# A change to a kernel

A Trainium2 kernel in raw Bass. Each change is traced through the code before it is run; then its result is given, and at the end why.

## The inputs

From the reference program:

~~~python
kernel_name = 'mk_cond_resid_d4_seqx_r2_8e0f27'
~~~

The reference program's inputs, by name, type and shape:

~~~text
x: float32 [4, 1024, 512]
cond_1024: float32 [4, 512]
L0_cond_Wx: float32 [512, 512]
L0_cond_Wh: float32 [512, 512]
L0_cond_b: float32 [512]
L1_cond_conv_b: float32 [512]
L1_cond_Wp: float32 [512, 128]
L1_cond_bp: float32 [128]
L1_cond_Ws: float32 [512, 64]
L1_cond_bs: float32 [64]
L1_cond_A_log: float32 [64]
L1_cond_dt_log: float32 [64]
L1_cond_Wo: float32 [64, 512]
L1_cond_bo: float32 [512]
L2_cond_Wx: float32 [512, 2048]
L2_cond_Wh: float32 [512, 2048]
L2_cond_b: float32 [2048]
L3_cond_base_layer: float32 [512, 512]
L3_cond_w1: float32 [512, 512]
L3_cond_b1: float32 [512]
L3_cond_w2: float32 [512, 8192]
L3_cond_b2: float32 [8192]
L3_cond_ln_g: float32 [512]
L3_cond_ln_b: float32 [512]
~~~

## The kernel

This version passes the check below. Parts that the changes do not touch are left out, as marked.

~~~python
import numpy as np
import concourse.bass as bass
from concourse import mybir
from contextlib import ExitStack
F32 = mybir.dt.float32
F16 = mybir.dt.float16
U32 = mybir.dt.uint32
ALU = mybir.AluOpType
ACT = mybir.ActivationFunctionType
AX = mybir.AxisListType
RMAX = bass.bass_isa.ReduceOp.max
P = 128
NB, T, D = 4, 1024, 512
CT = 32
NCH = T // CT
TOK = NB * CT
KB = D // P
QC = 32
NQ = P // QC
G = 4
GB = G * KB
NS = 64
TAPS = 4
RANK = 8
LN_EPS = 1e-5
H_SCALE = 4096.0
R_SCALE = 8192.0
NH = 2
HB = KB // NH
HG = G * HB
HW = HG * QC
RW = KB * QC
LO = 16
XS = 2 * LO
PIECES = [(a, a + 4) for a in range(0, CT, 4)]
W2C = 2048
W2G = 2 * D * RANK // W2C
W2N = W2G * KB
WQ = W2C // NQ
DP = WQ // RANK
W2BUFS = 3
VROWS = 56
XT_STEP = 4
HALO_STEP = 14
OUT_STEPS = [5, 11, 28, 29]
OUT_FREE_STEP = 8
SSM_MMS = [("u", TAPS - 1, b) for b in range(KB)] + [(c, k, b) for c in "BC" for k in range(TAPS) for b in range(KB)]
SSM_CUTS = [0, 9, 18, 27, 36]
EXP_STEP = 2
SERIES_STEP = 3
CT_STEP = 5
L0_STEPS = [6, 7, 8, 10]
X1_STEP = 6
WO_STEP = 9
X2_STEP = 10
HOLD_STEPS = [30, 31]
HS = CT * NB // 2
HT = HS // 2
LOG1P = (1.9999999998028126, 0.66666679307440023, 0.39998690902876916, 0.28620722106320493, 0.21393250697162652, 0.24413067815745709)
ARRIVE_STEP = 20
L2_STEP = 12
W1_STEP = 9
GELU_STEP = 10
W2_STEPS = [11, 12, 13, 14, 15, 16, 17, 18, 19, 20, 21, 23, 24, 25, 27, 28]
LMAX_STEP = 7
LMAX_W = 1024
LMAX_N = KB * G * D // LMAX_W
LSCALE_STEP = LMAX_STEP + LMAX_N
LSPLIT_STEP = LSCALE_STEP + 3
H0_STEPS = [LSPLIT_STEP + G * (k + 1) for k in range(KB)]
WPK_STEP = 3
CB_STEP = 5
AB_EXP_STEP = 1
SSM_PREP_STEP = AB_EXP_STEP + 1
EXP_TABLE_STEP = GELU_STEP + 2
GATE_SCALE_STEP = CT - 2
BASE_STEP = CT + 4
LAYER_STEPS = [CT + s for s in [5, 10, 11, 11] + list(range(12, 28)) + [28] * 3 + [29] * 3 + [30] * 3 + [31] * 3]
LAYER_W = D // 2
LAYER_ALT = 6
FIRST_HOLD = 6
assert len(LAYER_STEPS) == NB * KB * D // LAYER_W and len(W2_STEPS) == W2N
def chunk_work(i):
    return dict(rnn=0 <= i < NCH, l0=i >= 0 and i + 1 < NCH, l0_after=i >= 0 and i + 2 < NCH, mid=1 <= i <= NCH,
                lstm=2 <= i <= NCH + 1, out=3 <= i <= NCH + 2)
FIRST_FULL, LAST_FULL = 4, NCH - 3
assert (LAST_FULL + 1 - FIRST_FULL) % 2 == 0
HEAD = list(range(0, FIRST_FULL))
TAIL = list(range(LAST_FULL + 1, NCH + 3))
def resid_stack_kernel(nc, x, cond, l0_Wx, l0_Wh, l0_b, conv_b, Wp, bp, Ws, bs, A_log, dt_log, Wo, bo,
                       l2_Wx, l2_Wh, l2_b, base, w1, b1, w2, b2, ln_g, ln_b, out):
    ctx = ExitStack()
    with ctx:
        def sb(name, shape, dt=F32):
            return ctx.enter_context(nc.sbuf_tensor(name, shape, dt))
        def pb(name):
            return ctx.enter_context(nc.psum_tensor(name, [P, 512], F32))
        def sem(name):
            return ctx.enter_context(nc.semaphore(name))
        stage = sb("stage", [P, 3 * 2048])
        def reuse(at):
            return stage[:, at * KB * TOK:(at + 1) * KB * TOK]
# ... lines 103 to 117 left out
        b_BC = sb("ssm_bias", [P, 2])
# ... lines 119 to 123 left out
        spt = sb("softplus_A_dt", [P, 2])
# ... lines 125 to 135 left out
        def hidden(v):
            return v.rearrange("p (b t n) -> p b t n", b=KB, t=CT)
        HALO = TAPS - 1
# ... lines 139 to 152 left out
        tr = [[sb(f"lstm_sums_{h}{e}", [P, HG, XS + NB]) for e in range(2)] for h in range(NH)]
        gate = [sb(f"lstm_gates_2c{h}", [P, G + 1, HB * NB]) for h in range(NH)]
        cell = [t[:, G, :] for t in gate]
        prod = [sb(f"lstm_ig_fc{h}", [P, 2, HB * NB]) for h in range(NH)]
        o_s = [sb(f"lstm_o_scaled{h}", [P, HB * NB]) for h in range(NH)]
        tc = [sb(f"lstm_tanh_c{h}", [P, HB * NB]) for h in range(NH)]
        zabs, zmax, ez, den, rden, sr, qr, bt, ct, drive, pol_a, pol_b, st_ = [
            stage[:, 3 * 512 + HS * q:3 * 512 + HS * (q + 1)] for q in range(13)]
        wpk = stage[:, 6 * 512:10 * 512].rearrange("p (k b c) -> p k b c", k=TAPS, b=KB)
        wo2 = stage[:, 10 * 512:11 * 512]
        y = stage[:, 11 * 512:11 * 512 + TOK].rearrange("p (t n) -> p t n", n=NB)
        states = st_.rearrange("p (t n) -> p t n", n=2)
        st0 = sb("state0", [P, 2])
        spw = sb("softplus_work", [P, 9, 2])
        whl32 = wxl
        xl_flat = [t[:, :, :, :].rearrange("p t g n -> p (t g n)") for t in xl]
        w1s = xl_flat[1].rearrange("p (k n) -> p k n", k=KB)
        w2s = [layer[:, q, :, :].rearrange("p k d -> p (k d)") for q in range(W2BUFS)]
        whr32 = layer[:, W2BUFS - 1, :, :]
        xw = xl_flat[0].rearrange("p (e r a d) -> p e r a d", e=2, r=RANK, d=DP)
        xab = sb("x_a", [RANK, NB, D])
        b2q = xl_flat[1].rearrange("p (g n) -> p g n", g=W2G)
        xbb = xl_flat[1][0:RANK, :].rearrange("p (n d) -> p n d", n=NB)
# ... lines 176 to 181 left out
        psL0, psL1, psR, psOut, psX, psS, psA, psB = [pb(n) for n in
            ("ps_lstm0", "ps_lstm1", "ps_rnn", "ps_out", "ps_x", "ps_ssm", "ps_lstm_in_a", "ps_lstm_in_b")]
        psL = (psL0, psL1)
        arg_r = psR[:, RW:RW + KB * NB].rearrange("p (g n) -> p g n", n=NB)
        arg = [psL0[:, HW + h * HG * NB:HW + (h + 1) * HG * NB].rearrange("p (g n) -> p g n", n=NB) for h in range(NH)]
        psI = (psA, psB)
        def layer_bank(v):
            return psX if v >= LAYER_ALT and v % 2 else psOut
        d_rnnw, d_rnnx, d_x0, d_rows, d_crow, d_lstmw, d_w1, d_wx, d_ssm, d_xab, d_base, d_b2 = [sem(n) for n in
            ("d_rnnw", "d_rnnx", "d_x0", "d_rows", "d_crow", "d_lstmw", "d_w1", "d_wx", "d_ssm", "d_xab", "d_base", "d_b2")]
        d_w2 = [sem(f"d_w2_{q}") for q in range(W2BUFS)]
        q_id, q_vec, q_cleared = [sem(n) for n in ("q_id", "vec_chain", "cleared")]
        (rows_mm, x0_mm, x0_t, xr0_mm, rmax, rmax_all, r_scaled, r_hi, r_split, rnn_h0_mm, ln_var, ln_std, ln_rows, ln_mm, ln_t,
         w1_mm, hm_t, hm_ready, w2_mm, xw_raw, xw_ready, lmax_s, lmax_all, l_scaled, l_src, l_hi, l_split, lstm_h0_mm, ab_exp,
         ssm_consts, layer_mm, layer_ready, wpk_ready, cb_mm, cb_ready, lmax_row, lmax_top) = [sem(n) for n in (
# ... lines 197 to 215 left out
        def rows(w):
            return w.rearrange("(k p) n -> p k n", p=P)
        def pipeline(eng, body):
            for i in range(NCH + 3):
                body(i, i % 2, i, chunk_work(i), chunk_work(i - 1))
        def next_chunk(eng, name):
            eng.wait_ge(go[name], 1)
            eng.sem_clear(go[name])
        @block.sync
        def _(sp):
            x_v = x.rearrange("n (i t) d -> i n t d", t=CT)
            out_v = out.rearrange("n (i t) d -> i n t d", t=CT)
            def load_w2(q):
                g, k = q // KB, q % KB
                sp.dma_start(w2s[q % W2BUFS], w2[P * k:P * (k + 1), W2C * g:W2C * (g + 1)]).then_inc(d_w2[q % W2BUFS], 16)
# ... lines 231 to 236 left out
            for h in range(2):
                sp.dma_start(wo2[NS * h:NS * (h + 1), :], Wo[:, :]).then_inc(d_ssm, 16)
            sp.dma_start(whl32[:, :, :], rows(l2_Wh)).then_inc(d_lstmw, 16)
            sp.dma_start(w1s, rows(w1)).then_inc(d_w1, 16)
            for q in range(W2BUFS - 1):
                load_w2(q)
            def body(i, par, known, w, p):
                S, S_last = sets[par], sets[1 - par]
                if known == 1:
                    sp.wait_ge(l_split, NH * KB * G)
                    sp.wait_ge(lstm_h0_mm, KB)
                    sp.dma_start(wxl[:, :, :], rows(l2_Wx)).then_inc(d_wx, 16)
                if w["l0_after"]:
                    sp.wait_ge(S["xT_mm"], 1)
                    sp.dma_start(xrow[:, :], x_v[i + 2]).then_inc(S["next_x_arrived"], 16)
                if known == 0:
                    sp.wait_ge(r_split, KB)
                    sp.wait_ge(rnn_h0_mm, 1)
                    sp.wait_ge(w1_mm, 1)
                    for q in range(NQ):
                        sp.dma_start(b2q[QC * q:QC * q + NB, :, :],
                                     b2.rearrange("(g q n) -> q g n", q=NQ, n=WQ)[q:q + 1].to_broadcast([NB, W2G, WQ])).then_inc(d_b2, 16)
                    for q in range(W2BUFS - 1, W2N):
                        if q >= W2BUFS:
                            sp.wait_ge(w2_mm, q - W2BUFS + 1)
                        load_w2(q)
                    sp.dma_start(baseI, rows(base)).then_inc(d_base, 16)
                    for e, dst in ((0, xab[:, :, :]), (1, xbb)):
                        sp.wait_ge(xw_ready, W2G // 2 * (e + 1))
                        for q in range(NQ):
                            for n in range(NB):
                                sp.dma_start(dst[:, n, :].rearrange("r (a q d) -> r a q d", q=NQ, d=DP)[:, :, q, :],
                                             xw[QC * q + n:QC * q + n + 1, e, :, :, :]).then_inc(d_xab, 16)
                if p["out"]:
                    sp.wait_ge(S_last["out_stored"], 16 * NB)
                sp.wait_ge(arrive, 4)
                sp.sem_clear(set_range[1 - par])
                sp.sem_clear(arrive)
                for e in go.values():
                    sp.sem_inc(e, 1)
                if w["out"]:
                    sp.wait_ge(S["out_ready"], 1)
                    for n in range(NB):
                        sp.dma_start(out_v[i - 3, n], orow[CT * n:CT * (n + 1), :]).then_inc(S["out_stored"], 16)
# ... lines 281 to 283 left out
        def _(pool):
            nc.gpsimd.memset(ident[:, :], 0.0).then_inc(q_id, 1)
            pool.wait_ge(q_id, 1)
            nc.gpsimd.affine_select(out=ident[:, :], in_=ident[:, :], compare_op=ALU.not_equal, fill=1.0, base=0,
                                    pattern=[[-1, P]], channel_multiplier=1).then_inc(q_id, 1)
            pool.wait_ge(q_id, 2)
            nc.gpsimd.memset(y, 0.0).then_inc(q_id, 1)
            pool.wait_ge(q_id, 3)
            pool.wait_ge(rmax, 1)
            nc.gpsimd.partition_all_reduce(wmaxa[:, 0:1], wmax[:, 0:1], P, RMAX).then_inc(rmax_all, 1)
            def body(_i, par, known, w, p):
                S, S_last = sets[par], sets[1 - par]
                n = [0]
                def step(ins):
                    n[0] += 1
                    ins.then_inc(S["pool_done"], 1)
                    pool.wait_ge(S["pool_done"], n[0])
                Q = nc.gpsimd
                def fill(s):
                    for h in range(NH):
                        if s >= 2:
                            pool.wait_ge(S[f"lstm_summed{h}"], s - 1)
                        elif p["lstm"]:
                            pool.wait_ge(S_last[f"lstm_summed{h}"], CT - 1 + s)
                        Q.tensor_copy(tr[h][s % 2][:, :, XS:XS + NB],
                                      xl[par][:, s, h * HG:(h + 1) * HG, :]).then_inc(S[f"lstm_in_ready{h}"], 1)
                def fill_rnn(s):
                    if s >= 2:
                        pool.wait_ge(S["rnn_summed"], s - 1)
                    else:
                        if p["rnn"]:
                            pool.wait_ge(S_last["rnn_summed"], CT - 1 + s)
                        if s == 0 and p["l0"]:
                            pool.wait_ge(S_last["l0_ready"], KB)
                        if s == 0 and known == 0:
                            pool.wait_ge(x0_t, 1 + KB)
                    Q.tensor_copy(tr_r[s % 2][:, :, XS:XS + NB], xr[par][:, :, s, :]).then_inc(S["rnn_x_filled"], 1)
                def x1_piece(a, z, par=par, S=S):
                    pool.wait_ge(S["rnn_tanh"], z)
                    Q.tensor_tensor(x1T[par][:, :, HALO + a:HALO + z, :], xT[par][:, :, a:z, :], hr[:, :, a:z, :], ALU.add
                                    ).then_inc(S["x1_ready"], 1)
                def x3_piece(a, z, par=par, S=S):
                    for h in range(NH):
                        pool.wait_ge(S[f"lstm_h_ready{h}"], z)
                    Q.tensor_tensor(x3s[par][:, :, a:z, :], x2s[par][:, :, a:z, :], hl[:, :, a:z, :], ALU.add
                                    ).then_inc(S["x3_ready"], 1)
# ... lines 330 to 369 left out
        def _(act):
# ... lines 371 to 379 left out
            act.dma_start(vrow[52:56, :], row(ln_b, P)).then_inc(d_rows, 16)
            act.dma_start(nrow[0:2, :], row(bp, NS)).then_inc(d_rows, 16)
            act.dma_start(nrow[2:3, :], row(bs, NS)).then_inc(d_rows, 16)
            act.dma_start(nrow[3:4, :], row(A_log, NS)).then_inc(d_rows, 16)
            act.dma_start(nrow[4:5, :], row(dt_log, NS)).then_inc(d_rows, 16)
            act.wait_ge(ln_var, 1)
            nc.scalar.activation(stat[:, 3:4], stat[:, 2:3], ACT.Sqrt).then_inc(ln_std, 1)
            act.wait_ge(x0_mm, 1)
            nc.scalar.activation(xT[0].rearrange("p b t n -> p b n t"),
                                 psX[:, :].rearrange("p (b n t) -> p b n t", b=KB, n=NB), ACT.Identity).then_inc(x0_t, 1)
            act.dma_start(xrow[:, :], x.rearrange("n (i t) d -> i n t d", t=CT)[1]).then_inc(x_arrived, 16)
            nc.scalar.activation(stat[:, 6:7], stat[:, 2:3], ACT.Tanh).then_inc(ln_std, 1)
            act.wait_ge(r_scaled, 1)
            for k in range(KB):
                nc.scalar.activation(whr[:, k, 0, :, :].rearrange("p j (b c) -> p j b c", b=KB),
                                     whr32[:, k, :].rearrange("p (b j c) -> p j b c", b=KB, c=QC),
                                     ACT.Identity, scale=wscale[:, 0:1]).then_inc(r_hi, 1)
            act.wait_ge(r_scaled, 2)
            for m in range(KB):
                act.wait_ge(xr0_mm, m // 2 + 1)
                nc.scalar.activation(xr[0][:, m, :, :], (psA, psB)[m // 2][:, TOK * m:TOK * (m + 1)].rearrange("p (t n) -> p t n", n=NB),
                                     ACT.Identity, bias=b_rsc[:, m:m + 1], scale=xscale_r[:, :]).then_inc(x0_t, 1)
            gate_scale = act.alloc_register("gate_scale")
            rnn_scale = act.alloc_register("rnn_scale")
            act.reg_load(rnn_scale, unscale[0:1, 0:1].bitcast(U32))
            A = nc.scalar
            def body(_i, par, known, w, p):
                S, S_last = sets[par], sets[1 - par]
                def hidden_layer():
                    act.wait_ge(hm_t, 1)
                    for m in range(KB):
                        A.activation(hmT[:, m, 0:NB], hm_arg[:, m, 0:NB], ACT.Gelu, bias=b1T[:, m:m + 1]).then_inc(hm_ready, 1)
                def low_rank_rows(g):
                    act.wait_ge(w2_mm, KB * (g + 1))
                    A.activation(xw[:, g // (W2G // 2), :, g % (W2G // 2), :],
                                 (psB, psOut)[g % 2][:, 0:WQ].rearrange("p (d r) -> p r d", r=RANK), ACT.Copy).then_inc(xw_raw, 1)
                def lstm_weights(u):
                    k, g = u // G, u % G
                    src = whl32[:, k, g * D:(g + 1) * D]
                    if u == 0:
                        act.wait_ge(l_scaled, 1)
                    A.activation(src, src, ACT.Identity, scale=lgate[:, g // (G - 1):g // (G - 1) + 1]).then_inc(l_src, 1)
                    act.wait_ge(l_src, u + 1)
                    for h in range(NH):
                        A.activation(whl[:, k, h, 0, :, g * HB * QC:(g + 1) * HB * QC].rearrange("p j (b c) -> p j b c", b=HB),
                                     src.rearrange("p (h b j c) -> p h j b c", h=NH, b=HB, j=NQ)[:, h], ACT.Copy).then_inc(l_hi, 1)
                def gates(h, s):
                    act.wait_ge(S[f"lstm_summed{h}"], s + 1)
                    A.activation(gate[h][:, 0:G, :].rearrange("p g q -> p (g q)"), psL0[:, HW + h * HG * NB:HW + (h + 1) * HG * NB],
                                 ACT.Tanh, scale=gate_scale).then_inc(S[f"lstm_gated{h}"], 1)
                def out_gate(h, s):
                    act.wait_ge(S[f"lstm_gated{h}"], s + 1)
                    A.activation(o_s[h][:, :], gate[h][:, 2, :], ACT.Copy, scale=H_SCALE, bias=H_SCALE)
                def tanh_cell(h, s):
                    act.wait_ge(S[f"lstm_cell{h}"], s + 1)
                    A.activation(tc[h][:, :], cell[h], ACT.Tanh, scale=0.5).then_inc(S[f"lstm_tanhc{h}"], 1)
                for s in range(CT):
                    if w["lstm"]:
                        gates(0, s)
                        out_gate(0, s)
                        gates(1, s)
                        tanh_cell(0, s)
# ... lines 442 to 445 left out
                    if w["rnn"]:
                        act.wait_ge(S["rnn_summed"], s + 1)
                        A.activation(hr[:, :, s, :], arg_r, ACT.Tanh, scale=rnn_scale).then_inc(S["rnn_tanh"], 1)
                    if s == ARRIVE_STEP:
                        act.sem_inc(arrive, 1)
                    if known in (0, 1) and LSPLIT_STEP <= CT * known + s < LSPLIT_STEP + KB * G:
                        lstm_weights(CT * known + s - LSPLIT_STEP)
                    if known == 0:
# ... lines 454 to 457 left out
                        if WPK_STEP <= s < WPK_STEP + TAPS * KB // 2:
                            if s == WPK_STEP:
                                act.wait_ge(d_ssm, 16 * 4)
                            for u in range(2 * (s - WPK_STEP), 2 * (s - WPK_STEP + 1)):
                                k, b = u // KB, u % KB
                                A.activation(wpk[:, k, b, :], wp[:, b, :], ACT.Copy, scale=condT[:, b, k:k + 1]).then_inc(wpk_ready, 1)
                        if s == AB_EXP_STEP:
                            A.activation(spw[:, 0, :], ab, ACT.Abs).then_inc(ab_exp, 1)
                            act.wait_ge(ab_exp, 1)
                            A.activation(spw[:, 1, :], spw[:, 0, :], ACT.Exp, scale=-1.0).then_inc(ab_exp, 1)
                        if s == EXP_TABLE_STEP:
                            A.activation(spw[:, 8, :], spw[:, 0, :], ACT.Exp, scale=-1.0)
                        if s == GATE_SCALE_STEP:
                            act.reg_load(gate_scale, unscale[0:1, 1:2].bitcast(U32))
                    if w["l0"]:
# ... lines 473 to 477 left out
                        if s - 1 in L0_STEPS:
                            m = L0_STEPS.index(s - 1)
                            act.wait_ge(S["l0_mm"], m + 1)
                            A.activation(xr[1 - par][:, m, :, :],
                                         (psA, psX if known == 0 else psB)[m % 2][:, TOK * m:TOK * (m + 1)].rearrange("p (t n) -> p t n", n=NB),
                                         ACT.Identity, bias=b_rsc[:, m:m + 1], scale=xscale_r[:, :]).then_inc(S["l0_ready"], 1)
                    if w["mid"]:
                        if s == EXP_STEP:
                            act.wait_ge(S["b_mm"], 1)
                            A.activation(zabs, psS[:, 0:HS], ACT.Abs, bias=b_BC[:, 0:1]).then_inc(S["act_done"], 1)
                            act.wait_ge(S["act_done"], 1)
                            A.activation(ez, zabs, ACT.Exp, scale=-1.0).then_inc(S["exp_ready"], 1)
                        if s == EXP_STEP + 1:
                            A.activation(zmax, psS[:, 0:HS], ACT.Relu, bias=b_BC[:, 0:1]).then_inc(S["exp_ready"], 1)
                        if s == CT_STEP:
                            act.wait_ge(S["c_mm"], 1)
                            A.activation(ct, psB[:, 0:HS], ACT.Tanh, bias=b_BC[:, 1:2]).then_inc(S["ct_ready"], 1)
                        if X2_STEP <= s < X2_STEP + 2:
                            act.wait_ge(S["wo_mm"], 1)
                            for b in range(2 * (s - X2_STEP), 2 * (s - X2_STEP + 1)):
                                A.activation(x2[:, b, :, :], psX[:, TOK * b:TOK * (b + 1)].rearrange("p (t n) -> p t n", n=NB),
                                             ACT.Identity, bias=b_out[:, b:b + 1]).then_inc(S["x2_ready"], 1)
                        if s == X2_STEP + 2:
                            act.wait_ge(S["x2_ready"], KB)
# ... lines 502 to 504 left out
                        if L2_STEP < s <= L2_STEP + GB:
# ... lines 506 to 509 left out
                            A.activation(xl[1 - par][:, :, h * HG + g * HB + hb, :],
                                         psI[b % 2][:, TOK * b:TOK * (b + 1)].rearrange("p (t n) -> p t n", n=NB), ACT.Identity,
                                         bias=b_lsc[:, h, g, hb:hb + 1],
                                         scale=xscale[:, g // (G - 1):g // (G - 1) + 1]).then_inc(S["l2_ready"], 1)
                    if p["out"] and s == OUT_FREE_STEP:
                        act.wait_ge(S_last["out_stored"], 16 * NB)
                    if w["out"] and s == OUT_STEPS[-1] + 1:
                        act.wait_ge(S["out_mm"], 1)
                        A.activation(orow[:, :], psOut[:, :], ACT.Copy, scale=0.5 / H_SCALE).then_inc(S["out_ready"], 1)
                next_chunk(act, "act")
            pipeline(act, body)
        @block.vector
        def _(vec):
            n = [0]
            def prep(ins, wait=True):
                n[0] += 1
                ins.then_inc(q_vec, 1)
                if wait:
                    vec.wait_ge(q_vec, n[0])
            V = nc.vector
            CLEAR = [hrs[:, :, :], hls[:, :, :], cell[0], cell[1], st0[:, :], x1T[0][:, :, :, :], psL0[:, :], psL1[:, :], psR[:, :],
# ... lines 531 to 540 left out
            prep(V.reduce_sum(stat[:, 4:5], lnq[:, :], axis=AX.X))
            V.tensor_scalar(stat[:, 2:3], stat[:, 4:5], 1.0 / D, LN_EPS, ALU.mult, ALU.add).then_inc(ln_var, 1)
            vec.wait_ge(d_rnnw, 16)
            V.tensor_reduce(wmax[:, 0:1], whr32.rearrange("p k n -> p (k n)"), AX.X, ALU.max, apply_absolute_value=True).then_inc(rmax, 1)
            def scales(e, hs):
                prep(V.tensor_scalar(wpow[:, e:e + 1], wmaxa[:, e:e + 1], 1e-18, None, ALU.max))
                prep(V.tensor_scalar(wpow[:, e:e + 1].bitcast(U32), wpow[:, e:e + 1].bitcast(U32), 0x7F800000, None, ALU.bitwise_and))
                prep(V.tensor_scalar(wscale[:, e:e + 1].bitcast(U32), wpow[:, e:e + 1].bitcast(U32), 0x7F800000, None, ALU.bitwise_xor))
                prep(V.tensor_scalar(wscale[:, e:e + 1], wscale[:, e:e + 1], 4096.0, None, ALU.mult), wait=False)
                prep(V.tensor_scalar(unscale[:, e:e + 1], wpow[:, e:e + 1], 0.5 / 4096.0 / hs, None, ALU.mult))
            vec.wait_ge(rows_mm, 3)
# ... lines 552 to 571 left out
            def prepare(r):
# ... lines 573 to 617 left out
                if SSM_PREP_STEP <= r < SSM_PREP_STEP + 4:
                    a_exp, a_max, a_den, a_s, a_q, a_0, a_1 = [spw[:, q, :] for q in range(1, 8)]
                    if r == SSM_PREP_STEP:
                        vec.wait_ge(ab_exp, 2)
                        prep(V.tensor_scalar(a_max, ab, 0.0, None, ALU.max), wait=False)
                        prep(V.tensor_scalar(a_den, a_exp, 2.0, None, ALU.add))
                        prep(V.reciprocal(a_den, a_den))
# ... lines 625 to 640 left out
                if r == BASE_STEP:
                    vec.wait_ge(d_base, 16)
                    vec.wait_ge(q_id, 2)
                    for b in range(KB):
                        d = baseI[:, b, P * b:P * (b + 1)]
                        prep(V.scalar_tensor_tensor(out=d, in0=ident[:, :], scalar=2.0, in1=d, op0=ALU.mult, op1=ALU.add), wait=(b == KB - 1))
                for v in [v for v, at in enumerate(LAYER_STEPS) if at == r]:
                    u, own = v // 2, slice(LAYER_W * (v % 2), LAYER_W * (v % 2 + 1))
                    vec.wait_ge(layer_mm, v + 1)
                    V.tensor_tensor(layer[:, u // KB, u % KB, own], layer_bank(v)[:, 0:LAYER_W], baseI[:, u % KB, own], ALU.add
                                    ).then_inc(layer_ready, 1)
            def body(_i, par, known, w, p):
                S, S_last = sets[par], sets[1 - par]
                n = [0]
                def mark(ins):
                    n[0] += 1
                    ins.then_inc(S["vec_done"], 1)
                    return n[0]
                def half(t, h):
                    return t[:, h * HB:(h + 1) * HB]
                def transpose(h, s):
                    if known == 2 and s == 0:
                        vec.wait_ge(lstm_h0_mm, KB)
                    vec.wait_ge(S[f"lstm_mm{h}"], s + 1)
                    return mark(V.transpose(tr[h][s % 2][:, :, 0:QC], psL[h][:, 0:HW].rearrange("p (g c) -> p g c", c=QC)))
                def reduce(h, s, at):
                    vec.wait_ge(S["vec_done"], at)
                    three = tr[h][s % 2][:, :, :].rearrange("p g (s n) -> p g s n", n=NB)[:, :, 0:XS // NB + 1:LO // NB, :]
                    V.tensor_reduce(arg[h], three.rearrange("p g s n -> p g n s"), AX.X, ALU.add
                                    ).then_inc(S[f"lstm_summed{h}"], 1)
                def products(h, s):
                    vec.wait_ge(S[f"lstm_gated{h}"], s + 1)
                    return mark(V.scalar_tensor_tensor(out=prod[h][:, :, :], in0=gate[h][:, 0:2, :], scalar=1.0,
                                                       in1=gate[h][:, G - 1:G + 1, :], op0=ALU.add, op1=ALU.mult))
                def new_cell(h, at):
                    vec.wait_ge(S["vec_done"], at)
                    V.scalar_tensor_tensor(out=cell[h], in0=prod[h][:, 1, :], scalar=0.5, in1=prod[h][:, 0, :],
                                           op0=ALU.mult, op1=ALU.add).then_inc(S[f"lstm_cell{h}"], 1)
                def next_x_filled(h, s):
                    if s + 1 < CT:
                        vec.wait_ge(S[f"lstm_in_ready{h}"], s + 2)
                def tanh_done(h, s):
                    vec.wait_ge(S[f"lstm_tanhc{h}"], s + 1)
                o3 = [t[:, :].rearrange("p (b n) -> p b n", b=HB) for t in o_s]
                t3 = [t[:, :].rearrange("p (b n) -> p b n", b=HB) for t in tc]
                def h_part(h, s):
                    return mark(V.tensor_tensor(half(hl, h)[:, :, s, :], o3[h], t3[h], ALU.mult))
                def hi_part(h):
                    return mark(V.tensor_tensor(half(hls, h)[:, :, 0:NB], o3[h], t3[h], ALU.mult))
                def lo_part(h, s, at):
                    vec.wait_ge(S["vec_done"], at)
                    V.tensor_tensor(half(hls, h)[:, :, LO:LO + NB], half(hl, h)[:, :, s, :], half(hls, h)[:, :, 0:NB], ALU.subtract
                                    ).then_inc(S[f"lstm_h_ready{h}"], 1)
                def ssm_stage(s, part):
# ... lines 695 to 697 left out
                    if s == SERIES_STEP and part == 2:
                        vec.wait_ge(S["vec_done"], m_den[0])
                        mark(V.reciprocal(rden[:, 0:HT], den[:, 0:HT]))
                    if s == SERIES_STEP + 1 and part == 0:
                        m_den[0] = mark(V.reciprocal(rden[:, HT:HS], den[:, HT:HS]))
                    if s == SERIES_STEP + 1 and part == 2:
                        vec.wait_ge(S["vec_done"], m_den[0])
                        at = mark(V.tensor_tensor(sr, ez, rden, ALU.mult))
                        vec.wait_ge(S["vec_done"], at)
                        m_q[0] = mark(V.tensor_tensor(qr, sr, sr, ALU.mult))
                    if s == SERIES_STEP + 2 and part == 0:
                        vec.wait_ge(S["vec_done"], m_q[0])
                        m_p[0] = mark(V.tensor_scalar(pol_a, qr, LOG1P[5], None, ALU.mult))
                    if s == SERIES_STEP + 2 and part == 2:
# ... lines 712 to 718 left out
                    if s == SERIES_STEP + 4 and part == 0:
                        vec.wait_ge(S["exp_ready"], 2)
                        vec.wait_ge(S["vec_done"], m_p[0])
                        m_p[0] = mark(V.tensor_tensor(bt, pol_b, zmax, ALU.add))
                    if s == SERIES_STEP + 4 and part == 2:
                        vec.wait_ge(S["vec_done"], m_p[0])
                        at = mark(V.scalar_tensor_tensor(out=drive, in0=psS[:, HS:2 * HS], scalar=b_u, in1=bt, op0=ALU.add, op1=ALU.mult))
                        vec.wait_ge(S["vec_done"], at)
                        scan(0)
                    if s == SERIES_STEP + 5 and part == 0:
                        m_p[0] = scan(1)
                    if s == SERIES_STEP + 5 and part == 2:
                        vec.wait_ge(S["vec_done"], m_p[0])
                        vec.wait_ge(S["ct_ready"], 1)
                        mark(V.tensor_copy(st0[:, :], states[:, CT - 1, :]))
                        if known == 1:
                            vec.wait_ge(q_id, 3)
                        for h in range(2):
                            own = slice(NS * h, NS * (h + 1))
                            V.scalar_tensor_tensor(out=y[own, :, 2 * h:2 * h + 2], in0=states[own], scalar=spt[own, 1:2],
                                                   in1=ct.rearrange("p (t n) -> p t n", n=2)[own], op0=ALU.mult, op1=ALU.mult
                                                   ).then_inc(S["y_ready"], 1)
                def series(out_, in_, c, x_):
                    vec.wait_ge(S["vec_done"], m_p[0])
                    m_p[0] = mark(V.scalar_tensor_tensor(out=out_, in0=in_, scalar=c, in1=x_, op0=ALU.add, op1=ALU.mult))
                def scan(j):
                    dv = drive.rearrange("p (t n) -> p t n", n=2)
                    return mark(V.tensor_tensor_scan(states[:, :, j], decay[:, :], dv[:, :, j], st0[:, j:j + 1], ALU.mult, ALU.add))
                m_den, m_q, m_p = [0], [0], [0]
                def transpose_rnn(s):
                    if known == 0 and s == 0:
                        vec.wait_ge(rnn_h0_mm, 1)
                    vec.wait_ge(S["rnn_x_filled"], s + 1)
                    vec.wait_ge(S["rnn_mm"], s + 1)
                    return mark(V.transpose(tr_r[s % 2][:, :, 0:QC], psR[:, 0:RW].rearrange("p (g c) -> p g c", c=QC)))
                def reduce_rnn(s, at):
                    vec.wait_ge(S["vec_done"], at)
                    three = tr_r[s % 2][:, :, :].rearrange("p g (s n) -> p g s n", n=NB)[:, :, 0:XS // NB + 1:LO // NB, :]
                    V.tensor_reduce(arg_r, three.rearrange("p g s n -> p g n s"), AX.X, ALU.add).then_inc(S["rnn_summed"], 1)
                def rnn_hi(S_, s):
                    vec.wait_ge(S_["rnn_tanh"], s + 1)
                    V.tensor_scalar(hrs[:, :, 0:NB], hr[:, :, s, :], R_SCALE, None, ALU.mult).then_inc(S_["rnn_h_hi"], 1)
                def rnn_lo(S_, s):
                    vec.wait_ge(S_["rnn_h_hi"], s + 1)
                    V.scalar_tensor_tensor(out=hrs[:, :, LO:LO + NB], in0=hr[:, :, s, :], scalar=R_SCALE, in1=hrs[:, :, 0:NB],
                                           op0=ALU.mult, op1=ALU.subtract).then_inc(S_["rnn_h_ready"], 1)
# ... lines 765 to 770 left out
                for s in range(CT):
# ... lines 772 to 804 left out
                        reduce_rnn(s, r_at)
                    if w["mid"]:
                        ssm_stage(s, 2)
                    if w["rnn"] and (s + 1 < CT or not w["lstm"]):
                        rnn_hi(S, s)
                        rnn_lo(S, s)
                    if known in (0, 1):
                        prepare(CT * known + s)
                next_chunk(vec, "vec")
            pipeline(vec, body)
        @block.tensor
        def _(pe):
            mm = nc.tensor.matmul
            def hold(n, bank=psS):
                for _ in range(n):
                    mm(bank[:, 3 * TOK:4 * TOK], ident[:, :], ident[:, :], start=True, stop=True)
            pe.wait_ge(q_id, 2)
            hold(FIRST_HOLD, psOut)
            pe.wait_ge(d_x0, 16)
# ... lines 824 to 826 left out
            pe.wait_ge(d_rows, 16 * 12)
            mm(psS[:, 0:VROWS], vrow[:, :], ident[0:VROWS, 0:VROWS], start=True, stop=True).then_inc(rows_mm, 1)
            for h in range(2):
                mm(psS[NS * h:NS * (h + 1), VROWS:VROWS + 5], nrow[:, :], ident[0:5, 0:5], start=True, stop=True,
                   tile_position=(0, NS * h)).then_inc(rows_mm, 1)
            hold(FIRST_HOLD, psOut)
            pe.wait_ge(x0_t, 1)
# ... lines 834 to 843 left out
            def light(r):
                s = r % CT
                if r < CT:
                    return (r > 0 and s not in (XT_STEP, CB_STEP) and r not in W2_STEPS and r not in H0_STEPS
                            and s not in L0_STEPS)
                return s == X2_STEP + 1
            def prepare(r, S):
# ... lines 851 to 882 left out
                if r == LSCALE_STEP:
                    pe.wait_ge(lmax_s, 1)
                    mm(psL1[0:1, 0:P], wmax[:, 1:2], ident[:, :], start=True, stop=True).then_inc(lmax_row, 1)
                if r == LSCALE_STEP + 1:
                    pe.wait_ge(lmax_top, 1)
                    mm(psL1[:, P:P + 1], ident[0:1, 0:1].to_broadcast([1, P]), wmaxa[0:1, 1:2], start=True, stop=True).then_inc(lmax_all, 1)
                if r in H0_STEPS:
                    k = H0_STEPS.index(r)
# ... lines 891 to 900 left out
                for v in [v for v, at in enumerate(LAYER_STEPS) if at == r]:
                    u, own = v // 2, slice(LAYER_W * (v % 2), LAYER_W * (v % 2 + 1))
                    if v == 0:
                        pe.wait_ge(d_xab, 16 * 2 * NQ * NB)
                        pe.wait_ge(xw_raw, W2G)
                    if v == LAYER_ALT + 1:
                        pe.wait_ge(S["x2_ready"], KB)
                    if v >= 1:
                        pe.wait_ge(layer_ready, v - 1 if v > LAYER_ALT else v)
                    w_ = xab[:, u // KB, P * (u % KB):P * (u % KB + 1)]
                    mm(layer_bank(v)[:, 0:LAYER_W], w_, xbb[:, u // KB, own], start=True, stop=True).then_inc(layer_mm, 1)
            def body(_i, par, known, w, p):
                S, S_last = sets[par], sets[1 - par]
                for s in range(CT):
                    if s == ARRIVE_STEP:
# ... lines 916 to 920 left out
                        def products(h, k, parts=(0, 1)):
                            for e in parts:
                                for j in range(NQ):
                                    ins = mm(psL[h][QC * j:QC * j + LO + NB, 0:HW], hls[:, k, :], whl[:, k, h, e, j, :],
                                             start=(k == 0 and e == 0), stop=(k == KB - 1 and e == 1), tile_position=(0, QC * j))
                            return ins
# ... lines 927 to 958 left out
                            for k in range(KB):
                                for e in range(2):
                                    for j in range(NQ):
                                        last = mm(psR[QC * j:QC * j + LO + NB, 0:RW], hrs[:, k, :], whr[:, k, e, j, :],
                                                  start=(k == 0 and e == 0), stop=(k == KB - 1 and e == 1), tile_position=(0, QC * j))
                            last.then_inc(S["rnn_mm"], 1)
                    if known in (0, 1):
                        prepare(CT * known + s, S)
                    if w["out"] and s in OUT_STEPS:
                        k = OUT_STEPS.index(s)
                        if k == 0:
                            pe.wait_ge(S_last["x3_ready"], len(PIECES))
                            if known == 3:
                                pe.wait_ge(layer_ready, len(LAYER_STEPS))
                            if p["out"]:
                                pe.wait_ge(S_last["out_ready"], 1)
# ... lines 975 to 987 left out
                    if w["mid"] and s < len(SSM_CUTS) - 1:
# ... lines 989 to 994 left out
                        for q in range(SSM_CUTS[s], SSM_CUTS[s + 1]):
# ... lines 996 to 998 left out
                            for h in range(2):
                                o_ = dict(u=psS[NS * h:NS * (h + 1), HS:2 * HS], B=psS[NS * h:NS * (h + 1), 0:HS],
                                          C=psB[NS * h:NS * (h + 1), 0:HS])[c]
# ... lines 1002 to 1006 left out
                                last.then_inc(S["c_mm"], 1)
                    if w["l0"] and s in L0_STEPS:
                        m = L0_STEPS.index(s)
                        if m == 0:
                            pe.wait_ge(S["xT_ready"], 1)
                        if m == 1 and w["mid"]:
                            pe.wait_ge(S["ct_ready"], 1)
                        if m >= 2:
                            pe.wait_ge(S["l0_ready"], m - 1)
                        for k in range(KB):
                            last = rnn_in(mm, wxr, xT[1 - par], (psA, psX if known == 0 else psB)[m % 2], m, k)
                        last.then_inc(S["l0_mm"], 1)
                    if w["mid"] and X1_STEP <= s < X1_STEP + KB:
# ... lines 1020 to 1023 left out
                           start=(b == 0), stop=False)
                    if s in HOLD_STEPS and known != 1:
                        hold(3)
                    elif known in (0, 1) and light(CT * known + s):
                        hold(3)
                    if w["mid"] and s == WO_STEP:
                        pe.wait_ge(S["y_ready"], 2)
                        for b in range(KB):
                            last = mm(psX[:, TOK * b:TOK * (b + 1)], wo2[:, P * b:P * (b + 1)], y.rearrange("p t n -> p (t n)"),
                                      start=False, stop=(b == KB - 1))
                        last.then_inc(S["wo_mm"], 1)
                    if w["mid"] and L2_STEP <= s < L2_STEP + GB:
                        u = s - L2_STEP
                        g, b = u // KB, u % KB
                        if u == 0:
                            if known == 1:
# ... lines 1040 to 1051 left out
            pipeline(pe, body)
def x_transpose(mm, xrow, psX, ident, b):
    w_ = xrow[:, P * b:P * (b + 1)]
    return mm(psX[:, TOK * b:TOK * (b + 1)], w_, ident[:, :], start=True, stop=True)
def rnn_in(mm, wxr, xT, psI, m, k):
    w_ = wxr[:, k, P * m:P * (m + 1)]
    return mm(psI[:, TOK * m:TOK * (m + 1)], w_, xT[:, k, :, :].rearrange("p t n -> p (t n)"),
              start=(k == 0), stop=(k == KB - 1))
N_CLEAR = 13
_INS = ['x', 'cond_1024', 'L0_cond_Wx', 'L0_cond_Wh', 'L0_cond_b', 'L1_cond_conv_b', 'L1_cond_Wp', 'L1_cond_bp',
# ... lines 1062 to 1064 left out
def kernel(**inputs):
# ... lines 1066 to 1069 left out
    for name in _INS:
        a = np.ascontiguousarray(inputs[name])
        arrays[f"in_{name}"] = a
        args.append(nc.dram_tensor(f"in_{name}", a.shape, mybir.dt.from_np(a.dtype), kind="ExternalInput").ap())
    out = nc.dram_tensor("out_0", (NB, T, D), F32, kind="ExternalOutput").ap()
# ... lines 1075 to 1078 left out
~~~

## The check

Each version is built for the chip and then run in the instruction-level simulator with its race detector on. The run must end, and the outputs must be finite and agree with the reference within bounds. A version can fail by a data race, a semaphore race, a deadlock, NaN or inf, wrong values, a read of memory that it has not written, or a refusal by the build. The simulator fills memory that was never written with NaN and refuses most reads of bytes that still belong to an earlier tile. The race detector takes semaphore waits and drains, with what follows from them, as order. Queue order serves between TensorE's matmuls and transposes, except in the row-tile case below; on another engine it does not order a compute instruction's write after an earlier compute instruction's read, whatever the distance. It also counts as data races, when nothing orders them, two engines on one PSUM bank and 32-partition quadrant, reads included; two matmuls from different row tiles of one tiling mode into one bank and quadrant; and two Pool instructions in which different Q7 cores both read or both write the same 16 partitions, the cores being counted from each operand's start partition. A wait on an engine's compute instruction covers its earlier compute instructions. Most reads of SBUF or PSUM bytes last written under another tensor's name are refused, padding included.

## Change 1, to the kernel above

~~~diff
--- before.py
+++ after.py
@@ -42,18 +42,18 @@
 VROWS = 56
 XT_STEP = 4
 HALO_STEP = 14
-OUT_STEPS = [5, 11, 28, 29]
+OUT_STEPS = [11, 28, 29, 30]
 OUT_FREE_STEP = 8
 SSM_MMS = [("u", TAPS - 1, b) for b in range(KB)] + [(c, k, b) for c in "BC" for k in range(TAPS) for b in range(KB)]
-SSM_CUTS = [0, 9, 18, 27, 36]
+SSM_CUTS = [0, 7, 15, 23, 31, 31, 36]
 EXP_STEP = 2
 SERIES_STEP = 3
-CT_STEP = 5
+CT_STEP = 6
 L0_STEPS = [6, 7, 8, 10]
 X1_STEP = 6
 WO_STEP = 9
 X2_STEP = 10
-HOLD_STEPS = [30, 31]
+HOLD_STEPS = [31]
 HS = CT * NB // 2
 HT = HS // 2
 LOG1P = (1.9999999998028126, 0.66666679307440023, 0.39998690902876916, 0.28620722106320493, 0.21393250697162652, 0.24413067815745709)
@@ -75,9 +75,9 @@
 EXP_TABLE_STEP = GELU_STEP + 2
 GATE_SCALE_STEP = CT - 2
 BASE_STEP = CT + 4
-LAYER_STEPS = [CT + s for s in [5, 10, 11, 11] + list(range(12, 28)) + [28] * 3 + [29] * 3 + [30] * 3 + [31] * 3]
+LAYER_STEPS = [CT + s for s in [5, 9, 10, 11, 11] + list(range(12, 28)) + [28, 28, 29, 29, 30, 30, 31, 31, 31, CT + 5, CT + 11]]
 LAYER_W = D // 2
-LAYER_ALT = 6
+LAYER_ALT, LAYER_END = 6, 30
 FIRST_HOLD = 6
 assert len(LAYER_STEPS) == NB * KB * D // LAYER_W and len(W2_STEPS) == W2N
 def chunk_work(i):
@@ -156,11 +156,11 @@
         prod = [sb(f"lstm_ig_fc{h}", [P, 2, HB * NB]) for h in range(NH)]
         o_s = [sb(f"lstm_o_scaled{h}", [P, HB * NB]) for h in range(NH)]
         tc = [sb(f"lstm_tanh_c{h}", [P, HB * NB]) for h in range(NH)]
-        zabs, zmax, ez, den, rden, sr, qr, bt, ct, drive, pol_a, pol_b, st_ = [
-            stage[:, 3 * 512 + HS * q:3 * 512 + HS * (q + 1)] for q in range(13)]
+        zabs, zmax, ez, den, rden, sr, qr, bt, drive, pol_a, pol_b, st_ = [
+            stage[:, 3 * 512 + HS * q:3 * 512 + HS * (q + 1)] for q in range(12)]
         wpk = stage[:, 6 * 512:10 * 512].rearrange("p (k b c) -> p k b c", k=TAPS, b=KB)
         wo2 = stage[:, 10 * 512:11 * 512]
-        y = stage[:, 11 * 512:11 * 512 + TOK].rearrange("p (t n) -> p t n", n=NB)
+        y, ct = [stage[:, 11 * 512 + TOK * q:11 * 512 + TOK * (q + 1)].rearrange("p (h q) -> p h q", h=2) for q in range(2)]
         states = st_.rearrange("p (t n) -> p t n", n=2)
         st0 = sb("state0", [P, 2])
         spw = sb("softplus_work", [P, 9, 2])
@@ -186,7 +186,8 @@
         arg = [psL0[:, HW + h * HG * NB:HW + (h + 1) * HG * NB].rearrange("p (g n) -> p g n", n=NB) for h in range(NH)]
         psI = (psA, psB)
         def layer_bank(v):
-            return psX if v >= LAYER_ALT and v % 2 else psOut
+            return psX if LAYER_ALT <= v < LAYER_END and v % 2 else psOut
+        cell_p = [psL1[:, HW:HW + HB * NB], psR[:, RW + KB * NB:RW + KB * NB + HB * NB]]
         d_rnnw, d_rnnx, d_x0, d_rows, d_crow, d_lstmw, d_w1, d_wx, d_ssm, d_xab, d_base, d_b2 = [sem(n) for n in
             ("d_rnnw", "d_rnnx", "d_x0", "d_rows", "d_crow", "d_lstmw", "d_w1", "d_wx", "d_ssm", "d_xab", "d_base", "d_b2")]
         d_w2 = [sem(f"d_w2_{q}") for q in range(W2BUFS)]
@@ -240,9 +241,16 @@
             sp.dma_start(w1s, rows(w1)).then_inc(d_w1, 16)
             for q in range(W2BUFS - 1):
                 load_w2(q)
+            def layer_rows(e, dst):
+                sp.wait_ge(xw_ready, W2G // 2 * (e + 1))
+                for q in range(NQ):
+                    for n in range(NB):
+                        sp.dma_start(dst[:, n, :].rearrange("r (a q d) -> r a q d", q=NQ, d=DP)[:, :, q, :],
+                                     xw[QC * q + n:QC * q + n + 1, e, :, :, :]).then_inc(d_xab, 16)
             def body(i, par, known, w, p):
                 S, S_last = sets[par], sets[1 - par]
                 if known == 1:
+                    layer_rows(1, xbb)
                     sp.wait_ge(l_split, NH * KB * G)
                     sp.wait_ge(lstm_h0_mm, KB)
                     sp.dma_start(wxl[:, :, :], rows(l2_Wx)).then_inc(d_wx, 16)
@@ -261,12 +269,7 @@
                             sp.wait_ge(w2_mm, q - W2BUFS + 1)
                         load_w2(q)
                     sp.dma_start(baseI, rows(base)).then_inc(d_base, 16)
-                    for e, dst in ((0, xab[:, :, :]), (1, xbb)):
-                        sp.wait_ge(xw_ready, W2G // 2 * (e + 1))
-                        for q in range(NQ):
-                            for n in range(NB):
-                                sp.dma_start(dst[:, n, :].rearrange("r (a q d) -> r a q d", q=NQ, d=DP)[:, :, q, :],
-                                             xw[QC * q + n:QC * q + n + 1, e, :, :, :]).then_inc(d_xab, 16)
+                    layer_rows(0, xab[:, :, :])
                 if p["out"]:
                     sp.wait_ge(S_last["out_stored"], 16 * NB)
                 sp.wait_ge(arrive, 4)
@@ -287,7 +290,7 @@
             nc.gpsimd.affine_select(out=ident[:, :], in_=ident[:, :], compare_op=ALU.not_equal, fill=1.0, base=0,
                                     pattern=[[-1, P]], channel_multiplier=1).then_inc(q_id, 1)
             pool.wait_ge(q_id, 2)
-            nc.gpsimd.memset(y, 0.0).then_inc(q_id, 1)
+            nc.gpsimd.memset(ct, 0.0).then_inc(q_id, 1)
             pool.wait_ge(q_id, 3)
             pool.wait_ge(rmax, 1)
             nc.gpsimd.partition_all_reduce(wmaxa[:, 0:1], wmax[:, 0:1], P, RMAX).then_inc(rmax_all, 1)
@@ -432,7 +435,7 @@
                     A.activation(o_s[h][:, :], gate[h][:, 2, :], ACT.Copy, scale=H_SCALE, bias=H_SCALE)
                 def tanh_cell(h, s):
                     act.wait_ge(S[f"lstm_cell{h}"], s + 1)
-                    A.activation(tc[h][:, :], cell[h], ACT.Tanh, scale=0.5).then_inc(S[f"lstm_tanhc{h}"], 1)
+                    A.activation(tc[h][:, :], cell_p[h], ACT.Tanh, scale=0.5).then_inc(S[f"lstm_tanhc{h}"], 1)
                 for s in range(CT):
                     if w["lstm"]:
                         gates(0, s)
@@ -490,8 +493,12 @@
                         if s == EXP_STEP + 1:
                             A.activation(zmax, psS[:, 0:HS], ACT.Relu, bias=b_BC[:, 0:1]).then_inc(S["exp_ready"], 1)
                         if s == CT_STEP:
+                            if known == 1:
+                                act.wait_ge(q_id, 3)
                             act.wait_ge(S["c_mm"], 1)
-                            A.activation(ct, psB[:, 0:HS], ACT.Tanh, bias=b_BC[:, 1:2]).then_inc(S["ct_ready"], 1)
+                            for h in range(2):
+                                own = slice(NS * h, NS * (h + 1))
+                                A.activation(ct[own, h, :], psB[own, 0:HS], ACT.Tanh, bias=b_BC[own, 1:2]).then_inc(S["ct_ready"], 1)
                         if X2_STEP <= s < X2_STEP + 2:
                             act.wait_ge(S["wo_mm"], 1)
                             for b in range(2 * (s - X2_STEP), 2 * (s - X2_STEP + 1)):
@@ -674,8 +681,11 @@
                                                        in1=gate[h][:, G - 1:G + 1, :], op0=ALU.add, op1=ALU.mult))
                 def new_cell(h, at):
                     vec.wait_ge(S["vec_done"], at)
-                    V.scalar_tensor_tensor(out=cell[h], in0=prod[h][:, 1, :], scalar=0.5, in1=prod[h][:, 0, :],
+                    V.scalar_tensor_tensor(out=cell_p[h], in0=prod[h][:, 1, :], scalar=0.5, in1=prod[h][:, 0, :],
                                            op0=ALU.mult, op1=ALU.add).then_inc(S[f"lstm_cell{h}"], 1)
+                def keep_cell(h):
+                    return mark(V.scalar_tensor_tensor(out=cell[h], in0=prod[h][:, 1, :], scalar=0.5, in1=prod[h][:, 0, :],
+                                                       op0=ALU.mult, op1=ALU.add))
                 def next_x_filled(h, s):
                     if s + 1 < CT:
                         vec.wait_ge(S[f"lstm_in_ready{h}"], s + 2)
@@ -729,15 +739,10 @@
                         m_p[0] = scan(1)
                     if s == SERIES_STEP + 5 and part == 2:
                         vec.wait_ge(S["vec_done"], m_p[0])
-                        vec.wait_ge(S["ct_ready"], 1)
+                        vec.wait_ge(S["ct_ready"], 2)
                         mark(V.tensor_copy(st0[:, :], states[:, CT - 1, :]))
-                        if known == 1:
-                            vec.wait_ge(q_id, 3)
-                        for h in range(2):
-                            own = slice(NS * h, NS * (h + 1))
-                            V.scalar_tensor_tensor(out=y[own, :, 2 * h:2 * h + 2], in0=states[own], scalar=spt[own, 1:2],
-                                                   in1=ct.rearrange("p (t n) -> p t n", n=2)[own], op0=ALU.mult, op1=ALU.mult
-                                                   ).then_inc(S["y_ready"], 1)
+                        V.scalar_tensor_tensor(out=y, in0=st_.rearrange("p (h q) -> p h q", h=1).to_broadcast([P, 2, HS]),
+                                               scalar=spt[:, 1:2], in1=ct, op0=ALU.mult, op1=ALU.mult).then_inc(S["y_ready"], 1)
                 def series(out_, in_, c, x_):
                     vec.wait_ge(S["vec_done"], m_p[0])
                     m_p[0] = mark(V.scalar_tensor_tensor(out=out_, in0=in_, scalar=c, in1=x_, op0=ALU.add, op1=ALU.mult))
@@ -808,8 +813,13 @@
                     if w["rnn"] and (s + 1 < CT or not w["lstm"]):
                         rnn_hi(S, s)
                         rnn_lo(S, s)
-                    if known in (0, 1):
+                    if w["lstm"]:
+                        keep_cell(0)
+                        kept_at = keep_cell(1)
+                    if known in (0, 1, 2):
                         prepare(CT * known + s)
+                if w["lstm"]:
+                    vec.wait_ge(S["vec_done"], kept_at)
                 next_chunk(vec, "vec")
             pipeline(vec, body)
         @block.tensor
@@ -906,7 +916,7 @@
                     if v == LAYER_ALT + 1:
                         pe.wait_ge(S["x2_ready"], KB)
                     if v >= 1:
-                        pe.wait_ge(layer_ready, v - 1 if v > LAYER_ALT else v)
+                        pe.wait_ge(layer_ready, v - 1 if LAYER_ALT < v < LAYER_END else v)
                     w_ = xab[:, u // KB, P * (u % KB):P * (u % KB + 1)]
                     mm(layer_bank(v)[:, 0:LAYER_W], w_, xbb[:, u // KB, own], start=True, stop=True).then_inc(layer_mm, 1)
             def body(_i, par, known, w, p):
@@ -962,7 +972,7 @@
                                         last = mm(psR[QC * j:QC * j + LO + NB, 0:RW], hrs[:, k, :], whr[:, k, e, j, :],
                                                   start=(k == 0 and e == 0), stop=(k == KB - 1 and e == 1), tile_position=(0, QC * j))
                             last.then_inc(S["rnn_mm"], 1)
-                    if known in (0, 1):
+                    if known in (0, 1, 2):
                         prepare(CT * known + s, S)
                     if w["out"] and s in OUT_STEPS:
                         k = OUT_STEPS.index(s)
@@ -1010,7 +1020,7 @@
                         if m == 0:
                             pe.wait_ge(S["xT_ready"], 1)
                         if m == 1 and w["mid"]:
-                            pe.wait_ge(S["ct_ready"], 1)
+                            pe.wait_ge(S["ct_ready"], 2)
                         if m >= 2:
                             pe.wait_ge(S["l0_ready"], m - 1)
                         for k in range(KB):
@@ -1027,10 +1037,10 @@
                     elif known in (0, 1) and light(CT * known + s):
                         hold(3)
                     if w["mid"] and s == WO_STEP:
-                        pe.wait_ge(S["y_ready"], 2)
+                        pe.wait_ge(S["y_ready"], 1)
                         for b in range(KB):
-                            last = mm(psX[:, TOK * b:TOK * (b + 1)], wo2[:, P * b:P * (b + 1)], y.rearrange("p t n -> p (t n)"),
-                                      start=False, stop=(b == KB - 1))
+                            last = mm(psX[:, TOK * b:TOK * (b + 1)].rearrange("p (t h n) -> p h t n", h=2, n=2), wo2[:, P * b:P * (b + 1)],
+                                      y.rearrange("p h (t n) -> p h t n", n=2), start=False, stop=(b == KB - 1))
                         last.then_inc(S["wo_mm"], 1)
                     if w["mid"] and L2_STEP <= s < L2_STEP + GB:
                         u = s - L2_STEP
~~~

### Trace

1. Hunks in order.
   - Constants: `OUT_STEPS`, `SSM_CUTS` (six slices), `CT_STEP` 6, `HOLD_STEPS` [31].
   - `LAYER_STEPS` gains two entries in chunk 2; `LAYER_END` is 30.
   - `stage` slices: `ct` moves next to `y`, both `[P,2,64]`.
   - `layer_bank` is bounded; `cell_p` goes to psL1 and psR.
   - SP: the `xbb` DMAs move to chunk 1 (`d_xab`, `xw_ready`).
   - Pool clears `ct` instead of `y`.
   - ACT: `tanh_cell` reads `cell_p`; `ct` is written in two halves, so `ct_ready` reaches 2.
   - DVE: `new_cell`, `keep_cell`, a single `y` op (`y_ready` 1), `prepare` in chunk 2, a wait on `kept_at`.
   - PE: layer wait, `prepare` in chunk 2, new counts, permuted `wo` matmul.

2. SSM cuts. `SSM_MMS` has u at 0..3, B at 4..19, C at 20..35. Step 2 now issues 15..22, so B still ends in step 2, where ACT waits `b_mm` at `EXP_STEP`. Step 4 is empty; step 5 issues 31..35 and C ends there. ACT waits `c_mm` at step 6, after PE's step 5. PE's L0 m=1 at step 7 writes psB after `ct_ready` 2, so both ACT reads are over. L0 m=0 at step 6 uses psA. Could PE write psS under ACT or DVE reads? After B only C runs, in psB; the hold at 31 follows the step-7 `drive` read. The inner waits of this loop are left out. The counts agree.

3. `ct` and `y`. TOK=128, so `y` is columns 5632..5759 and `ct` 5760..5887 of 6144. Other users of the second range would be in left-out lines. Pool zeroes `ct`; ACT waits `q_id` 3 in chunk 1 and writes `ct[0:64,0,:]` and `ct[64:128,1,:]`. The opposite halves stay zero for ever. DVE waits `ct_ready` 2, which also carries the memset's order, then writes `y[p,h,q] = states[p,q]*spt*ct[p,h,q]`. The broadcast shape is [128,2,64] on all three. Zero times finite states gives the former zeros. The next chunk's ACT write follows the DVE read through `y_ready`, PE, `wo_mm` and ACT's own wait.

4. `wo` order. `y` index h*64+t*2+n goes to psX column t*4+h*2+n, which is t*4+(2h+n), the old token order. The output slice of 128 columns is viewed (t 32, h 2, n 2) and the moving operand has the same h,t,n dims. It accumulates with `start=False` into the same columns as before. `y_ready` now has one increment and the waiter asks for 1. Values hold.

5. Layer list. 5+16+11 = 32 entries, equal to 4*4*512/256. v=0 is chunk 1 step 5, v=1 step 9, v=4 step 11, v=7 step 14, v=27..29 step 31, v=30 chunk 2 step 5, v=31 chunk 2 step 11. v=7 first uses psX and waits `x2_ready` 4, from ACT steps 10 and 11. v=29 (psX) waits `layer_ready` 28; v=30 (psOut) waits 30; v=31 waits 31. Both engines call `prepare` in chunk 2, so `layer_mm` 32 and `layer_ready` 32 are reached.

6. Can chunk 2's transposes into psX meet DVE's read of v=29? That read is issued at the end of DVE's chunk 1. PE's LSTM step 1 in chunk 2 waits for `lstm_h_ready` from a later DVE instruction, so `XT_STEP` 4 comes after it. Closed. psOut has no output matmul before chunk 3, where PE waits `layer_ready` 32.

7. Is `xbb` still intact at v=31? It lies in `xl_flat[1]`. In chunk 2 par=0, so ACT writes `xl[1]` from step 13, after PE's L2 matmul of step 12, which is behind v=31 on PE. MATMULs complete in program order, and the wait covers earlier ones. Closed by `if L2_STEP < s`. In chunk 1 ACT writes `xl[0]`, the DMA source `xw`, only from step 13; PE has waited `d_xab` 512 at step 5, and that needs both batches complete. `baseI`'s declaration is left out, so its life until chunk 2 step 11 cannot be read directly.

8. SP motion. In chunk 0 SP waits `xw_ready` 2, then releases `go` earlier than before. In chunk 1 it waits `xw_ready` 4, which comes from the W2 work of steps up to 28 and nothing SP does in chunk 1. `b2q` and `w1s` share `xl_flat[1]`, but four ready marks follow their last uses. The only `d_xab` wait is for the total, so partial counts cannot mislead. No cycle appears.

9. Output steps. out_mm now ends in step 30 and ACT reads psOut at 31. PE's wait on `S_last["out_ready"]` at step 11 precedes its arrive at 20, so the clear is ordered. The x3 buffer read at 30 is rewritten in the next chunk's first pieces, behind `lstm_h_ready`, hence behind later PE work. The hold at 30 has gone, so nothing waits on it.

10. `cell_p` placement. HW=256: half 0 is psL1 columns 256..263; half 1 is psR columns 144..151, beyond `arg_r` at 128..143. Both are fp32 PSUM writes by VectorE and reads by ScalarE, which are legal. The PSUM page's bank-by-quadrant rule makes disjoint columns no defence, so order is needed.
    - psL1: PE's next h=1 products need `hls`, and half 0 of that is written only after `tanh_done(0)`. ACT's `gates(1,s)` precedes `tanh_cell(0,s)` and waits `lstm_summed1`, which follows the transpose out of psL1.
    - psR: the next RNN matmuls need `rnn_h_ready`, which follows `rnn_tanh`; that is printed after left-out lines that should hold `tanh_cell(1)`.

11. Still to test: does DVE write `cell_p[0]` before reading h=1's transpose, or touch psR for `transpose_rnn`/`reduce_rnn` while ACT reads `cell_p[1]`? Those DVE calls are in left-out lines of `body`, with only `reduce_rnn(s, r_at)` visible near the end. The ACT order suits the chosen banks: two halves in separate banks, neither in psL0, which `gates` reads. This remains the thinnest spot, with no printed conflict.

12. `keep_cell`. It recomputes the same expression into SBUF `cell[h]` from `prod[h]`, for which `new_cell` waited. The next step's `reduce` waits on a later transpose's `vec_done` mark, covering `keep_cell` before `products` reads `cell` or overwrites `prod`. ACT no longer reads `cell`, and `gates` writes other columns. At a chunk's end the explicit wait on `kept_at` carries the order over the change of set. No stale read.

13. Weighing. No printed line gives a certain fault: counts, permutation, bank hand-over and buffer lives agree. The riskiest new access is ACT's read of `cell_p[1]` in psR against DVE's RNN work; the printed chain through `rnn_tanh` and `rnn_h_ready` closes it against PE, while the DVE side rests on left-out order. A pass is forecast, with a PSUM bank race as the main alternative.

Verdict before the run: it passes the check (chance of passing: 69 in 100).

### Result

The version passed the check. It also gave the right result on a Trainium2 chip.

## Why change 1 passed

A near version failed with a data race:

~~~text
RaceCondition: Single-core race (core 0)
READ(lstm_in_1) without proper synchronization with prior op WRITE(lstm_in_1) which is Activation instruction #426, but this READ is only synchronized with Activation instructions through #425.
Prior Instruction I-9557 : ACT Activation wait:S[l2_mm_0]>=15 out=[dt.float32@lstm_in_1_set+56:[[2048, 128], [64, 32], [1, 4]]] in=[dt.float32@ps_lstm_in_a_set+256:[[512, 128], [1, 128]], dt.float32@b_lstm_scaled_set+14:[[16, 128], [1, 1]], dt.float32@lstm_in_scale_set+1:[[2, 128], [1, 1]], 0] func=ActivationFunctionType.Identity  update:S[l2_ready_0]++1
[cut]
~~~

From that version to this one:

~~~diff
--- before.py
+++ after.py
@@ -76,7 +76,7 @@
 GATE_SCALE_STEP = CT - 2
 BASE_STEP = CT + 4
-LAYER_STEPS = [CT + s for s in [5, 10, 11, 11] + list(range(12, 28)) + [28, 28, 29, 29, 30, 30, 31, 31, CT + 11, CT + 28, CT + 29, CT + 30]]
+LAYER_STEPS = [CT + s for s in [5, 9, 10, 11, 11] + list(range(12, 28)) + [28, 28, 29, 29, 30, 30, 31, 31, 31, CT + 5, CT + 11]]
 LAYER_W = D // 2
-LAYER_ALT = 6
+LAYER_ALT, LAYER_END = 6, 30
 FIRST_HOLD = 6
 assert len(LAYER_STEPS) == NB * KB * D // LAYER_W and len(W2_STEPS) == W2N
@@ -187,5 +187,5 @@
         psI = (psA, psB)
         def layer_bank(v):
-            return psX if v >= LAYER_ALT and v % 2 else psOut
+            return psX if LAYER_ALT <= v < LAYER_END and v % 2 else psOut
         cell_p = [psL1[:, HW:HW + HB * NB], psR[:, RW + KB * NB:RW + KB * NB + HB * NB]]
         d_rnnw, d_rnnx, d_x0, d_rows, d_crow, d_lstmw, d_w1, d_wx, d_ssm, d_xab, d_base, d_b2 = [sem(n) for n in
@@ -917,5 +917,5 @@
                         pe.wait_ge(S["x2_ready"], KB)
                     if v >= 1:
-                        pe.wait_ge(layer_ready, v - 1 if v > LAYER_ALT else v)
+                        pe.wait_ge(layer_ready, v - 1 if LAYER_ALT < v < LAYER_END else v)
                     w_ = xab[:, u // KB, P * (u % KB):P * (u % KB + 1)]
                     mm(layer_bank(v)[:, 0:LAYER_W], w_, xbb[:, u // KB, own], start=True, stop=True).then_inc(layer_mm, 1)
~~~

The easiest place to break was the life of `xbb`, which is `xl_flat[1][0:RANK, :]`, the same bytes as `xl[1]`. In chunk 2 `par` is 0, so ACT writes `xl[1 - par]`, that is `xl[1]`, under `if L2_STEP < s`: first at step 13.

`LAYER_STEPS` keeps this right: its last two entries, `CT + 5, CT + 11`, put v=30 and v=31 in chunk 2 at steps 5 and 11. PE issues v=31 before the L2 matmul of step 12. ACT's write waits for that L2 work (the message prints its `l2_mm_0` wait), and a wait on an engine's compute instruction covers its earlier compute instructions.

The near list put v=29, v=30 and v=31 at chunk 2 steps 28, 29 and 30. The message names the write: `lstm_in_1_set+56` after `l2_mm_0]>=15`, which is u=14, done by ACT at step 27. The reader is not named; likely it is PE's v=29 matmul at step 28, ordered with ACT only through the instruction before that write, #425. A wait alone would still leave `xbb` overwritten there: wrong values, not run.

The deciding rule, overwriting only after an ordered last read, comes from the code's aliasing and the message. The bank and wait edits do not bear on it.

The trace in hindsight. Step 7 decided it: it asked whether `xbb` is intact at v=31 and closed it with the step-13 write, the hazard the near run shows.

One false step, 2: "After B only C runs, in psB". `light` also gives a `hold(3)` into psS in chunk 1 at step 11, and chunk 1 has no hold at 31 (`known != 1`). It is harmless: PE's step-9 wait on `y_ready` already follows the `drive` read.

Steps 10 and 11 rested on left-out DVE calls, step 6 partly on left-out PE waits, and step 7 left `baseI`'s life open. The pass shows no race there in the simulator; the right chip result is one run and does not prove order.

To carry over. When reads of an aliased buffer are moved to later steps or chunks, find the first step at which its other name is rewritten there, and check that the last read is ordered before that write.
